# A change to a kernel

A Trainium2 kernel in Tile. Each change is traced through the code before it is run; then its result is given, and at the end why.

## The inputs

The reference program's inputs, by name, type and shape:

~~~text
x: float32 [64, 1024, 14, 14]
L0_conv_w1: float32 [256, 1024, 1, 1]
L0_conv_b1: float32 [256]
L0_conv_g1: float32 [256]
L0_conv_be1: float32 [256]
L0_conv_w2: float32 [256, 256, 3, 3]
L0_conv_b2: float32 [256]
L0_conv_g2: float32 [256]
L0_conv_be2: float32 [256]
L0_conv_w3: float32 [1024, 256, 1, 1]
L0_conv_b3: float32 [1024]
L0_conv_g3: float32 [1024]
L0_conv_be3: float32 [1024]
L0_conv_residual_scale: float32 [1]
L1_conv_w1: float32 [256, 1024, 1, 1]
L1_conv_b1: float32 [256]
L1_conv_g1: float32 [256]
L1_conv_be1: float32 [256]
L1_conv_w2: float32 [256, 256, 3, 3]
L1_conv_b2: float32 [256]
L1_conv_g2: float32 [256]
L1_conv_be2: float32 [256]
L1_conv_w3: float32 [1024, 256, 1, 1]
L1_conv_b3: float32 [1024]
L1_conv_g3: float32 [1024]
L1_conv_be3: float32 [1024]
L1_conv_residual_scale: float32 [1]
~~~

## The kernel

This version passes the check below. Parts that the changes do not touch are left out, as marked.

~~~python
import itertools
from contextlib import ExitStack
from functools import partial
import concourse.bass as bass
import concourse.tile as tile
from concourse import masks, mybir
from concourse._compat import with_exitstack
FP = mybir.dt.float32
AF = mybir.ActivationFunctionType
ALU = mybir.AluOpType
P = 128
N, C, H, W = 64, 1024, 14, 14
HW = H * W
M = 256
CS = C // P
MS = M // P
G = 2
T = N // G
PX = G * HW
WH = W // 2
EPS = 1e-5
NPX = N * HW
CH = 2
NZT = 6
FIRST, LAST = 12, 1
RUN = 3 * P
STEP = 4 * RUN
STEPS = (NPX - (FIRST + LAST) * CH * P) // STEP
LAG = 14
GI = 8
NG = N // GI
GPX = GI * HW
RT, NF = 4, 6
LINE = GI * W
BUFS = dict(ua=3, ub=3, t=2, r=4, sums=3, diffs=4, v=3, ls=3, f=2)
PARTS = 5
FOUR = 0, 2, 3, 4, 5
NKS = [4 if i in FOUR else 5 for i in range(NF)]
NK = max(NKS)
D1D2, D0, D3, D1, D2 = range(5)
SUM, DIFF, D0M2, D3M1 = range(4)
ODD, EVEN = range(2)
COLUMNS = "odd", "even"
B1, G1, BE1, B2, G2, BE2 = (MS * i for i in range(6))
B3, G3, BE3 = (6 * MS + CS * i for i in range(3))
RS = 6 * MS + 3 * CS
NPAR = RS + 1
@with_exitstack
def bottlenecks(ctx: ExitStack, tc: tile.TileContext, x, w1s, w2s, w3s, pars, out):
    nc = tc.nc
    keep = ctx.enter_context(tc.tile_pool(name="keep", bufs=1))
    small = ctx.enter_context(tc.tile_pool(name="small", bufs=2))
    dram = ctx.enter_context(tc.tile_pool(name="dram", bufs=1, space=bass.MemoryType.DRAM))
    y_all = keep.tile([P, MS, NPX], FP, tag="y", name="y")
    y_grp = y_all.rearrange("p s (g h l) -> p s g h l", g=NG, h=H)
    mids = [dram.tile([P, CS * PX], FP, tag=f"mid{t}", name=f"mid{t}") for t in range(T)]
    us = [
        [dram.tile([P, MS, MS, NKS[i], P], FP, tag=f"u{b}_{i}", name=f"u{b}_{i}") for i in range(NF)]
        for b in range(2)
    ]
    def two(t, s):
        j = t % (GI // G)
        return y_grp[:, s, t // (GI // G), :, j * G * W : (j + 1) * G * W]
    class Psum:
        def __init__(self, scope, cycle, **bufs):
            self.pool = scope.enter_context(tc.tile_pool(name="psum", bufs=1, space=bass.MemoryType.PSUM))
            self.cycle, self.bufs = itertools.cycle(cycle), bufs
        def tile(self, n=PX, tag=None):
            tag = tag or next(self.cycle)
            return self.pool.tile([P, 512], FP, tag=tag, name=tag, bufs=self.bufs.get(tag, 1))[:, :n]
    def load_x(pool, b, t, parts=1):
        xt = pool.tile([P, CS, PX], FP, tag="x", name=f"x_{b}_{t}")
        n = CS // parts
        for i in range(parts):
            nc.sync.dma_start(
                out=xt[:, i * n : (i + 1) * n, :].rearrange("p s f -> p (s f)"),
                in_=(x[t] if b == 0 else mids[t])[:, i * n * PX : (i + 1) * n * PX],
            )
        return xt
    def load_w1(pool, b, queue):
        w = pool.tile([P, MS, 2, CS // 2, P], FP, tag="w1", name=f"w1_{b}")
        for h in range(2):
            for o in range(MS):
                queue.dma_start(out=w[:, o, h], in_=w1s[b][:, o, h])
        return w
    def sums_tile(pool, n):
        return pool.tile([P, n, 4 * CS // 2 * P], FP, tag="ws", name="ws")
    def combine(a, s):
        s = s.rearrange("p (i s m) -> p i s m", i=4, m=P)
        s = [s[:, i] for i in range(4)]
        tc.keep_in_program_order(nc.vector.tensor_add(s[0], a[1][0], a[1][1]))
        nc.vector.tensor_sub(s[1], s[0], a[0][0])
        tc.keep_in_program_order(nc.vector.tensor_sub(s[2], a[0][0], a[1][0]))
        nc.vector.tensor_sub(s[3], a[0][1], s[1])
        return a, s
    def combine_w1(w, s):
        return combine([[w[:, o, h] for h in range(2)] for o in range(MS)], s)
    def combine_w3(w, s):
        n = CS // 2
        return combine([[w[:, k, o * n : (o + 1) * n] for k in range(MS)] for o in range(2)], s)
    def load_w3(pool, b):
        w = pool.tile([P, MS, CS, P], FP, tag="w3", name=f"w3_{b}")
        nc.sync.dma_start(out=w, in_=w3s[b])
        return w
    def matmul(*args, **kw):
        tc.keep_in_program_order(nc.tensor.matmul(*args, **kw))
    def filters(eng, b, s, o, spare, pinned=False):
        first, second = spare
        w, n = 3 * P, NK * P
        g = first[:, : 3 * w].rearrange("p (r m) -> p r m", r=3)
        even, quad = first[:, 3 * w : 4 * w], first[:, 4 * w : 5 * w]
        rest, twice = first[:, 5 * w + n :], second[:, 4 * n : 4 * n + w]
        nc.sync.dma_start(out=g, in_=w2s[b][:, s, o])
        yield
        def scaled(to, v, by):
            eng.tensor_scalar(to, v, by, None, ALU.mult)
        ins = eng.tensor_tensor(even, g[:, 0], g[:, 2], ALU.add)
        if pinned:
            tc.keep_in_program_order(ins)
        scaled(quad, g[:, 2], 4.0)
        eng.tensor_tensor(quad, quad, g[:, 0], ALU.add)
        scaled(twice, g[:, 1], 2.0)
        parts = {
            0: (g[:, 0], None, None, 1.0 / 4),
            1: (even, g[:, 1], ALU.add, -1.0 / 6),
            2: (even, g[:, 1], ALU.subtract, -1.0 / 6),
            3: (quad, twice, ALU.add, 1.0 / 24),
            4: (quad, twice, ALU.subtract, 1.0 / 24),
            5: (g[:, 2], None, None, 1.0),
        }
        for i, (row, more, op, by) in parts.items():
            u = second[:, (i - 1) * n :] if more is not None else first[:, 3 * w :][:, (2 * w if i == 0 else 0) :]
            u = u[:, : NKS[i] * P].rearrange("p (k m) -> p k m", k=NKS[i])
            if more is not None:
                v = rest[:, :w]
                eng.tensor_tensor(v, row, more, op)
                row = v
            if i in FOUR:
                r0, r1, r2 = (row[:, k * P : (k + 1) * P] for k in range(3))
                ends = rest[:, w : w + P]
                eng.tensor_tensor(ends, r0, r2, ALU.add)
                eng.tensor_tensor(u[:, SUM], ends, r1, ALU.add)
                eng.tensor_tensor(u[:, DIFF], ends, r1, ALU.subtract)
                scaled(u[:, SUM : DIFF + 1], u[:, SUM : DIFF + 1], 0.5 * by)
                scaled(u[:, D0M2], r0, -by)
                scaled(u[:, D3M1], r2, by)
            else:
                row = row.rearrange("p (k m) -> p k m", k=3)
                scaled(u[:, D0 : D3 + 1], row[:, 0::2], by)
                scaled(u[:, D1D2], row[:, 1], by)
                eng.tensor_tensor(
                    u[:, D1 : D2 + 1], u[:, D0 : D3 + 1], u[:, D1D2 : D1D2 + 1].to_broadcast([P, 2, P]), ALU.subtract
                )
            nc.gpsimd.dma_start(out=us[b][i][:, s, o], in_=u)
            yield
    class Seven:
        def bank(self, tag):
            return self.psum.tile(self.n, self.prefix + tag)
        def p1(self):
            self.y = self.bank("y")
            yield from self.product(self.y, self.a[0][0], self.b[0][0], True)
            self.after1()
        def p2(self):
            self.x = self.bank("x")
            yield from self.product(self.x, self.a[0][1], self.b[1][0], True)
            self.after2()
        def p3(self):
            yield from self.product(self.p, self.s[3], self.b[1][1], False)
            self.after3()
        def p4(self):
            yield from self.product(self.y, self.a[1][1], self.t4, False)
            self.after4()
        def p5(self):
            self.p = self.bank("p")
            yield from self.product(self.p, self.s[0], self.t1, True)
            self.after5()
        def p6(self):
            yield from self.product(self.y, self.s[1], self.t2, False)
            self.after6()
        def p7(self):
            yield from self.product(self.y, self.s[2], self.t3, False)
            self.after7()
        def last(self):
            yield from self.p3()
            yield from self.p4()
    def stream(items):
        before = None
        for now in items:
            yield from now.p1()
            if before is not None:
                yield from before.last()
            yield from now.p6()
            if before is not None:
                before.end()
            yield from now.p2()
            yield from now.p5()
            yield from now.p7()
            before = now
        yield from before.last()
        before.end()
    def act(*args, **kw):
        tc.keep_in_program_order(nc.scalar.activation(*args, **kw))
    class Conv1(Seven):
        prefix = "a"
        def __init__(self, psum, pool, xs, ts, w1, par, stats):
            self.psum, self.pool, self.ts, self.par, self.stats = psum, pool, ts, par, stats
            self.a, self.s = w1
            self.n = n = len(xs) * PX // 2
            px = [slice(0, n)] * 2 if len(xs) == 2 else [slice(0, n), slice(n, 2 * n)]
            self.b = [
                [xt[:, h * CS // 2 : (h + 1) * CS // 2, p] for xt, p in zip((xs[0], xs[-1]), px)] for h in range(2)
            ]
        def sum(self, i):
            return self.pool.tile([P, CS // 2, self.n], FP, tag=f"at{i}", name=f"at{i}")
        def product(self, bank, w, b, start):
            n = CS // 2
            for i in range(n):
                matmul(bank, w[:, i, :], b[:, i, :], start=start and i == 0, stop=i == n - 1, skip_group_check=True)
                yield
        def saved(self, tag):
            v = self.pool.tile([P, self.n], FP, tag=tag, name=tag)
            act(v, self.y, AF.Copy)
            return v
        def last(self):
            yield from self.p4()
            yield from self.p3()
        def end(self):
            if self.ts[-1] == T - 1 - len(self.ts):
                summarize(self.stats, T // 2 - 1, T - len(self.ts), PX)
        def result(self, o, i, bank, more=None):
            bias = self.par[:, B1 + o : B1 + o + 1]
            if len(self.ts) == 2:
                y = whole = two(self.ts[i], o)
            else:
                whole = two(self.ts[0], o)
                y = whole[:, i * H // 2 : (i + 1) * H // 2]
            ps, more = (v and v.rearrange("p (h l) -> p h l", l=G * W) for v in (bank, more))
            if more is None:
                act(y, ps, AF.Identity, bias=bias)
            else:
                nc.vector.scalar_tensor_tensor(y, ps, bias, more, ALU.add, ALU.add)
            if len(self.ts) == 2 or o != i:
                nc.vector.bn_stats(self.stats[:, o, self.ts[i % len(self.ts)], :], whole)
        def after1(self):
            self.u1 = self.saved("au1")
            self.t1, self.t2, self.t3 = (self.sum(i) for i in range(1, 4))
            nc.vector.tensor_sub(self.t3, self.b[1][1], self.b[0][1])
            nc.vector.tensor_add(self.t2, self.t3, self.b[0][0])
            nc.vector.tensor_sub(self.t1, self.b[0][1], self.b[0][0])
        def after2(self):
            self.result(0, 0, self.x, self.u1)
        def after3(self):
            self.result(0, 1, self.p, self.u2)
        def after4(self):
            self.result(1, 0, self.y)
        def after5(self):
            pass
        def after6(self):
            self.u2 = self.saved("au2")
            self.t4 = self.sum(4)
            nc.vector.tensor_sub(self.t4, self.b[1][0], self.t2)
        def after7(self):
            self.result(1, 1, self.p, self.saved("au3"))
    def column_sums(pool, ys, n):
        sums = []
        for i in range(4):
            v = pool.tile([P, n], FP, tag=f"ct{i}", name=f"ct{i}", bufs=2 if i > 1 else 1)
            sums.append(v.rearrange("p (h l) -> p h l", l=G * W))
        t1, t2, t3, t4 = sums
        nc.vector.tensor_sub(t3, ys[1][1], ys[0][1])
        nc.vector.tensor_add(t2, t3, ys[0][0])
        nc.vector.tensor_sub(t1, ys[0][1], ys[0][0])
        nc.vector.tensor_sub(t4, ys[1][0], t2)
        return sums
    class Conv3(Seven):
        prefix = "c"
        def __init__(self, psum, pool, xt, q, n, ys, sums, w3, aff, to):
            self.psum, self.pool, self.xt, self.n = psum, pool, xt, n
            self.o, self.to = (q, q + CS // 2), to
            (a, s), (self.scale, self.shift) = w3, aff
            self.a, self.s = [[w[:, q] for w in row] for row in a], [w[:, q] for w in s]
            self.b, (self.t1, self.t2, self.t3, self.t4) = ys, sums
            self.u12 = pool.tile([P, 2 * n], FP, tag="cu12", name="cu12", bufs=2)
        def product(self, bank, w, b, start):
            matmul(
                bank.rearrange("p (h l) -> p h l", l=G * W), w, b, start=start, stop=True, skip_group_check=True
            )
            yield
        def saved(self, v, row):
            o = self.o[row]
            act(v, self.y, AF.Identity, scale=self.scale[:, o : o + 1])
            return v
        def part(self, row, i):
            return self.xt[:, self.o[row], i * self.n : (i + 1) * self.n]
        def add(self, row, i, bank):
            o, v = self.o[row], self.part(row, i)
            nc.vector.scalar_tensor_tensor(v, bank, self.scale[:, o : o + 1], v, ALU.mult, ALU.add)
        def relu(self, row):
            o = self.o[row]
            v = self.xt[:, o, :]
            act(v, v, AF.Relu, bias=self.shift[:, o : o + 1])
        def after1(self):
            self.saved(self.u12[:, : self.n], 0)
        def after6(self):
            self.saved(self.u12[:, self.n :], 0)
        def after2(self):
            self.add(0, 0, self.x)
        def after5(self):
            self.add(1, 1, self.p)
        def after7(self):
            u3 = self.saved(self.pool.tile([P, self.n], FP, tag="cu3", name="cu3", bufs=2), 1)
            nc.gpsimd.tensor_add(self.part(1, 1), self.part(1, 1), u3)
        def after3(self):
            self.add(0, 1, self.p)
            v = self.xt[:, self.o[0], :]
            nc.gpsimd.tensor_add(v, v, self.u12)
        def after4(self):
            self.add(1, 0, self.y)
        def end(self):
            for row in range(2):
                self.relu(row)
            if self.to is not None:
                nc.scalar.dma_start(out=self.to, in_=self.xt.rearrange("p s f -> p (s f)"))
    class Conv3Pair(Conv3):
        def part(self, row, i):
            return self.xt[i][:, self.o[row], :]
        def after3(self):
            self.add(0, 1, self.p)
            for i in range(2):
                v = self.part(0, i)
                nc.gpsimd.tensor_add(v, v, self.u12[:, i * self.n : (i + 1) * self.n])
        def end(self):
            for i in range(2):
                o, v = self.o[0], self.part(0, i)
                act(v, v, AF.Relu, bias=self.shift[:, o : o + 1])
        def go_out(self):
            for i in range(2):
                o, v = self.o[1], self.part(1, i)
                tc.keep_in_program_order(
                    nc.vector.tensor_scalar(v, v, self.shift[:, o : o + 1], 0.0, ALU.add, ALU.max)
                )
            q, step = self.o[0], CS // 2
            for i in range(2):
                nc.sync.dma_start(
                    out=self.to[i].rearrange("p (s f) -> p s f", s=CS)[:, q::step, :], in_=self.xt[i][:, q::step, :]
                )
    def plain_conv1(psum, t, xt, a, par, stats):
        banks = [psum.tile() for o in range(MS)]
        for h in range(2):
            for o, ps in enumerate(banks):
                for s in range(CS // 2):
                    matmul(ps, a[o][h][:, s], xt[:, h * CS // 2 + s], start=h + s == 0, stop=h + s == CS // 2)
        for o, ps in enumerate(banks):
            y = two(t, o)
            nc.scalar.activation(
                y, ps.rearrange("p (h l) -> p h l", h=H), AF.Identity, bias=par[:, B1 + o : B1 + o + 1]
            )
            nc.vector.bn_stats(stats[:, o, t, :], y)
    def norm(s, y, aff, act=nc.scalar.activation):
        scale, shift = aff
        act(y, y, AF.Relu, bias=shift[:, s : s + 1], scale=scale[:, s : s + 1])
    def norm_vector(s, y, aff):
        scale, shift = aff
        nc.vector.tensor_scalar(y, y, scale[:, s : s + 1], shift[:, s : s + 1], ALU.mult, ALU.add)
        nc.vector.tensor_scalar(y, y, 0.0, None, ALU.max)
    def conv2(psum, pool, b, par, aff, stats):
        order = (1, 2), (3, 4), (NF - 1, 0)
        pairs = [(g, p) for g in range(NG) for p in order]
        each = list(itertools.product(range(MS), range(MS)))
        for tag in COLUMNS * 2:
            n = MS * RT * GI * WH
            matmul(psum.tile(n, tag), ident, ident[:, :1].to_broadcast([P, n]), start=True, stop=True)
        full = RT - 1
        moments = small.tile([P, MS, 2, NG - 2], FP, tag="moments", name="moments")
        center = small.tile([P, MS], FP, tag="center", name="center")
        first_stats = pool.tile([P, MS, PARTS, nc.vector.BN_STATS_DIM], FP, tag="first_stats", name="first_stats")
        idle = pool.tile([P, GPX], FP, tag="idle", name="idle")
        def rows(g, s, k, first, end):
            return y_grp[:, s, g, 4 * first + k - 1 : 4 * end + k - 4 : 4, :]
        def new(tag, tiles=RT):
            v = pool.tile([P, MS * RT * LINE], FP, tag=tag, name=tag, bufs=BUFS.get(tag, 1))
            return v[:, : MS * tiles * LINE].rearrange("p (s r l) -> p s r l", s=MS, r=tiles)
        def last(to, g, k, by, s=slice(0, MS)):
            nc.scalar.activation(to[:, s, RT - 1, :], y_grp[:, s, g, 4 * (RT - 1) + k - 1, :], AF.Copy, scale=by)
        def stt(to, a, by, c):
            nc.vector.scalar_tensor_tensor(to, a, by, c, ALU.mult, ALU.add)
        def combine(g, pair, between=None):
            ra, rb = (new("r", full if pair[0] == 3 else RT) for i in range(2))
            def ready(i, r):
                lines = (full if i in (3, 4) else RT) * GI
                r = r.rearrange("p s r (i w) -> p s (r i) w", i=GI)
                def half(tag):
                    return pool.tile([P, MS, RT * GI, WH], FP, tag=tag, name=tag, bufs=BUFS[tag])[:, :, :lines]
                sums, diffs = half("sums"), None
                nc.vector.tensor_add(sums, r[:, :, :, WH:], r[:, :, :, :WH])
                if i in FOUR:
                    diffs = half("diffs")
                    nc.gpsimd.tensor_sub(diffs, r[:, :, :, :WH], r[:, :, :, WH:])
                    v = pool.tile([P, MS * RT * GI * W], FP, tag="v", name="v", bufs=BUFS["v"])
# ... lines 400 to 409 left out
                for tag, a, e in (("ua", 0, 1), ("ub", 1, NKS[i])):
                    n = MS * MS * (NK - 1 if a else 1) * P
                    v = pool.tile([P, n], FP, tag=tag, name=tag, bufs=BUFS[tag])
# ... lines 413 to 457 left out
        class Products:
            def __init__(self, i, lines, r, sums, diffs, u, first):
                self.i, self.lines, self.n = i, lines, lines * WH
                self.r, self.sums, self.diffs, self.u, self.first = r, sums, diffs, u, first
                self.four = i in FOUR
            def bank(self, tag):
                return psum.tile(MS * self.n, tag).rearrange("p (o n) -> p o n", o=MS)
            def filter(self, s, o, k):
                return self.u[1][:, s, o, k - 1] if k else self.u[0][:, s, o, 0]
            def whole(self, tag, k, v):
                to = self.bank(tag)
                for o, s in each:
                    matmul(
                        to[:, o], self.filter(s, o, k), v[:, s].rearrange("p l c -> p (l c)"),
                        start=(s == 0), stop=(s == MS - 1),
                    )
                return to
            def biased(self, to, m):
                for v in to:
                    if self.i == 1:
                        for o in range(MS):
                            nc.scalar.activation(v[:, o], m[:, o], AF.Identity, bias=par[:, B2 + o : B2 + o + 1])
                    else:
                        nc.scalar.activation(v, m, AF.Copy)
            def later(self, k, v, op):
                l = self.whole("l", k, v)
                ls = pool.tile([P, MS * RT * GI * WH], FP, tag="ls", name="ls", bufs=BUFS["ls"])
                self.ls, self.op = ls[:, : MS * self.n].rearrange("p (o n) -> p o n", o=MS), op
                self.biased([self.ls], l)
            def start(self):
                self.ls = None
                self.banks = {q: self.bank(COLUMNS[q]) for q in (EVEN, ODD)}
                if not self.first:
                    self.biased(self.banks.values(), self.whole("m", 0, self.sums))
            def middle(self):
                if self.four:
                    self.later(DIFF, self.diffs, ALU.subtract)
# ... lines 495 to 516 left out
            def column(self, q, v=None):
                v = self.banks[q] if v is None else v
                return v.rearrange("p o (l c) -> p (o l) c", c=WH)
            def add(self, q, to, v):
                nc.vector.tensor_tensor(to, v, self.column(q, self.ls), ALU.add if q == EVEN else self.op)
        def half(f, q):
            return f.rearrange("p o r (i q c) -> p q (o r i) c", i=GI, q=2)[:, q]
        def outputs(c):
            f = new("f", c.lines // GI)
            for q in c.banks:
                c.add(q, half(f, q), c.column(q))
            return f
        def finish():
# ... lines 530 to 532 left out
                def stat(k, lines):
                    if to is not None:
                        for o in range(MS):
                            nc.vector.bn_stats(to[:, o, k, :], lines[:, o])
# ... lines 537 to 584 left out
            yield
        def entry(half, count, mean, var):
            to = stats[:, :, 0, 3 * half : 3 * half + 3]
            nc.vector.memset(to[:, :, 0], float(count))
            nc.vector.tensor_copy(to[:, :, 1], mean)
            nc.vector.tensor_scalar(to[:, :, 2], var, float(count), None, ALU.mult)
        def begin():
            mv = small.tile([P, MS, nc.vector.BN_AGGR_DIM], FP, tag="mv_first", name="mv_first")
            for o in range(MS):
                nc.vector.bn_aggr(mv[:, o, :], first_stats[:, o].rearrange("p t f -> p (t f)"))
            nc.vector.tensor_scalar(center, mv[:, :, 0], -1.0, None, ALU.mult)
            entry(0, GPX, mv[:, :, 0], mv[:, :, 1])
        def moment(g, o, k):
            act(
                idle, y_all[:, o, g * GPX : (g + 1) * GPX], (AF.Identity, AF.Square)[k], bias=center[:, o : o + 1],
                accum_out=moments[:, o, k, g - 1 : g],
            )
        def merge():
            n = GPX * (NG - 2)
            m = small.tile([P, MS, 2], FP, tag="m12", name="m12")
            for o in range(MS):
                nc.vector.tensor_reduce(m[:, o], moments[:, o], mybir.AxisListType.X, ALU.add)
            nc.vector.tensor_scalar(m, m, 1.0 / n, None, ALU.mult)
            var = small.tile([P, MS], FP, tag="m12var", name="m12var")
            nc.vector.tensor_mul(var, m[:, :, 0], m[:, :, 0])
            nc.vector.tensor_sub(var, m[:, :, 1], var)
            nc.vector.tensor_sub(m[:, :, 0], m[:, :, 0], center)
            entry(1, n, m[:, :, 0], var)
        top = 8
        norm(0, y_grp[:, 0, 0], aff)
        norm_vector(1, y_grp[:, 1, 0, :top], aff)
        def items():
            for g, pair in pairs:
                first = (g, pair) == pairs[0]
                for item in combine(g, pair, partial(norm, 1, y_grp[:, 1, 0, top:], aff) if first else None):
                    yield item
        def long_work(g, k):
            if g + 1 < NG and k in (1, 2):
                norm(k - 1, y_grp[:, k - 1, g + 1], aff, act)
                return
            i = (0, None, None, 1, 2, 3)[k] if g + 1 < NG else k
            if g > 1 and i < 4:
                moment(g - 1, i // 2, i % 2)
# ... lines 628 to 647 left out
    def conv3(psum, t, o, w3):
        ps = psum.tile()
        for s in range(MS):
            matmul(
                ps.rearrange("p (h l) -> p h l", h=H), w3[:, s, o, :], two(t, s), start=(s == 0), stop=(s == MS - 1)
            )
        return ps
    def gram(psum, pool, homes, aff, less, beside):
        g0, g1 = psum.tile(M + 1, "cp"), psum.tile(P + 1, "ap")
        zts = [pool.tile([P, CH, M + 1], FP, tag=f"zt{i}", name=f"zt{i}") for i in range(NZT)]
# ... lines 658 to 667 left out
        def spread(k):
            x = homes[k % 2][:, : MS * STEP].rearrange("p (s j f) -> p s j f", s=MS, j=4)
            for i, j in itertools.product(range(4), range(4)):
                queue = nc.gpsimd if (4 * i + j) % 8 in (2, 5, 7) else nc.sync
                a = start + k * STEP + i * RUN
                queue.dma_start(out=x[32 * i : 32 * i + 32, :, j], in_=y_all[32 * j : 32 * j + 32, :, a : a + RUN])
            return x.rearrange("p s j f -> p (s j) f")
        def by_tensor(a):
            tp = psum.tile(CH * M)
# ... lines 677 to 687 left out
        def by_vector(x, i):
            zt = next(zts)
            tc.keep_in_program_order(
                nc.vector.transpose(
                    zt[:, :, :M].rearrange("p b (n c) -> p b n c", c=32),
                    x[:, :, i * CH * 32 : (i + 1) * CH * 32].rearrange("p n (b r) -> p b n r", r=32),
                )
            )
            return zt
        def pairs():
            for i in range(FIRST):
                yield by_tensor(i * CH * P)
            for k in range(STEPS):
                x = ready.pop(0)
                for i in range(RUN // (CH * 32)):
                    yield by_vector(x, i)
                if k + 2 < STEPS:
                    ready.append(spread(k + 2))
            for i in range(LAST):
                yield by_tensor(NPX - (LAST - i) * CH * P)
        ready = [spread(k) for k in range(2)]
        total = NPX // (CH * P)
        before = None
        for k, zt in enumerate(itertools.chain(pairs(), (None,))):
            if before is not None:
                for c in range(CH):
                    first, last = k == 1 and c == 0, k == total and c == CH - 1
                    matmul(g0, before[:, c, 0:P], before[:, c, :], start=first, stop=last)
                    matmul(g1, before[:, c, P:M], before[:, c, P:], start=first, stop=last)
            before = zt
            if k in beside:
                beside[k]()
        return g0, g1
    def conv3_stats(psum, one, grams, w3, mv):
        g0p, g1p = grams
        g0 = one.tile([P, M + 1], FP, tag="g0", name="g0")
        g1 = one.tile([P, P + 1], FP, tag="g1", name="g1")
        off = one.tile([P, P], FP, tag="goff", name="goff")
        nc.vector.tensor_scalar(g0, g0p, 1.0 / NPX, None, ALU.mult)
        nc.scalar.activation(g1, g1p, AF.Copy, scale=1.0 / NPX)
        nc.vector.tensor_scalar(off, g0[:, P:M], 2.0, None, ALU.mult)
        means = g0[:, M:], g1[:, P:]
        quad = psum.tile(2 * CS, "ax").rearrange("p (o k) -> p o k", k=2)
        ones = one.tile([P, 1], FP, tag="ones", name="ones")
        nc.vector.memset(ones, 1.0)
        half = CS // 2
        q = one.tile([P, MS, C], FP, tag="q", name="q")
        for h in range(2):
            cols = slice(h * half, (h + 1) * half)
            t0, t1 = psum.tile(half * P), psum.tile(half * P)
            matmul(t0, g0[:, 0:P], w3[:, 0, cols, :], start=True, stop=True)
            matmul(t1, off, w3[:, 0, cols, :], start=True, stop=False)
            matmul(t1, g1[:, 0:P], w3[:, 1, cols, :], start=False, stop=True)
            qs = [q[:, s, h * half * P : (h + 1) * half * P] for s in range(MS)]
            for s, t in ((0, t0), (1, t1)):
                nc.vector.tensor_mul(qs[s], t, w3[:, s, cols, :].rearrange("p o c -> p (o c)"))
            nc.vector.tensor_add(qs[0], qs[0], qs[1])
        for o in range(CS):
            for s in range(MS):
                matmul(quad[:, o, 0:1], w3[:, s, o, :], means[s], start=(s == 0), stop=(s == MS - 1))
        for o in range(CS):
            matmul(quad[:, o, 1:2], q[:, 0, o * P : (o + 1) * P], ones, start=True, stop=True)
        nc.vector.tensor_copy(mv, quad)
        sq = small.tile([P, CS], FP, tag="sq", name="sq")
        nc.vector.tensor_mul(sq, mv[:, :, 0], mv[:, :, 0])
        nc.vector.tensor_sub(mv[:, :, 1], mv[:, :, 1], sq)
    def residual(psum, xt, b, t, w3, aff, made=()):
        scale, shift = aff
        to = mids[t] if b == 0 else out[t]
        step = 2 if b == 1 and t == T - 1 else CS
        for o in range(CS):
            ps = made[o] if o < len(made) else conv3(psum, t, o, w3)
            v = xt[:, o, :]
            nc.vector.scalar_tensor_tensor(v, ps, scale[:, o : o + 1], v, ALU.mult, ALU.add)
            nc.scalar.activation(v, v, AF.Relu, bias=shift[:, o : o + 1])
            if (o + 1) % step == 0:
                queue = nc.gpsimd if step == CS else nc.sync
                queue.dma_start(
                    out=to[:, (o + 1 - step) * PX : (o + 1) * PX],
                    in_=xt[:, o + 1 - step : o + 1, :].rearrange("p s f -> p (s f)"),
                )
    def final(psum, pool, xpool, xs, a, w3, aff):
        units = []
        def pairs():
            for t in range(1, T - 1, 2):
                ys = [[two(t + i, s) for i in range(2)] for s in range(MS)]
                sums = column_sums(pool, ys, PX)
                for q in range(CS // 2):
                    units.append(Conv3Pair(psum, pool, xs[t : t + 2], q, PX, ys, sums, w3, aff, out[t : t + 2]))
                    yield units[-1]
                    while len(units) > 2:
                        units.pop(0).go_out()
                    if q == 1:
                        for i in range(len(xs), min(t + 5, T)):
                            xs.append(load_x(xpool, 1, i))
        for _ in stream(pairs()):
            pass
        for unit in units:
            unit.go_out()
        residual(psum, xs[T - 1], 1, T - 1, a, aff)
    def fused(psum, pool, xpool, xs, w1, w3, aff, par, stats):
        def last_convs():
            for t in range(1, T):
                if t + 1 < T:
                    xs.append(load_x(xpool, 0, t + 1))
                ys = [[two(t, s)[:, i * H // 2 : (i + 1) * H // 2] for i in range(2)] for s in range(MS)]
                n = PX // 2
                sums = column_sums(pool, ys, n)
                for q in range(CS // 2):
                    yield Conv3(psum, pool, xs[t], q, n, ys, sums, w3, aff, mids[t] if q == CS // 2 - 1 else None)
        def first_convs():
            for t in range(T):
                yield Conv1(psum, pool, xs[t : t + 1], (t,), w1, par, stats)
        a, c = stream(first_convs()), stream(last_convs())
        for i in range(LAG):
            next(c)
        while True:
            more = next(a, "end"), next(c, "end")
            if more == ("end", "end"):
                break
    def stats_tile(n, name):
        return keep.tile([P, n, T, nc.vector.BN_STATS_DIM], FP, tag=f"stats{n}", name=name)
    def summarize(stats, half, end, count):
        n = stats.shape[1]
        mv = small.tile([P, n, 2, nc.vector.BN_AGGR_DIM], FP, tag=f"part{n}", name="part")
        bounds = 0, half, end
# ... lines 814 to 818 left out
        for h in range(2):
            to, c = stats[:, :, end - 1, 3 * h : 3 * h + 3], float(count * (bounds[h + 1] - bounds[h]))
            nc.vector.memset(to[:, :, 0:1], c)
            nc.vector.tensor_copy(to[:, :, 1:2], mv[:, :, h, 0:1])
            nc.vector.tensor_scalar(to[:, :, 2:3], mv[:, :, h, 1:2], c, None, ALU.mult)
    def aggregate(stats, first):
        n = stats.shape[1]
        mv = small.tile([P, n, nc.vector.BN_AGGR_DIM], FP, tag=f"mv{n}", name="mv")
        for o in range(n):
            nc.vector.bn_aggr(mv[:, o, :], stats[:, o, first:, :].rearrange("p t f -> p (t f)"))
        return mv
    def affine(mv, n, par, g, be, conv_bias=None):
        def tl(name):
            return small.tile([P, n], FP, tag=f"{name}{n}", name=name)
        v, sd, r, q = tl("v"), tl("sd"), tl("r"), tl("q")
        nc.scalar.activation(sd, mv[:, :, 1], AF.Sqrt, bias=eps)
        nc.vector.tensor_scalar(v, mv[:, :, 1], EPS, None, ALU.add)
        nc.vector.reciprocal(r, sd)
        nc.vector.tensor_mul(q, r, v)
        nc.vector.scalar_tensor_tensor(q, q, -0.5, r, ALU.mult, ALU.mult)
        nc.vector.scalar_tensor_tensor(r, q, 1.5, r, ALU.add, ALU.mult)
        scale, shift = tl("scale"), tl("shift")
        nc.vector.tensor_mul(scale, r, par[:, g : g + n])
        if conv_bias is None:
            off = mv[:, :, 0]
        else:
            off = tl("off")
            bias = par[:, conv_bias : conv_bias + n]
            nc.vector.tensor_add(off, mv[:, :, 0], bias)
            nc.vector.tensor_sub(off, off, bias)
        nc.vector.scalar_tensor_tensor(shift, off, -1.0, scale, ALU.mult, ALU.mult)
        nc.vector.tensor_add(shift, shift, par[:, be : be + n])
        return scale, shift
    def softplus(par):
        a = par[:, RS : RS + 1]
        def tl(name):
            return small.tile([P, 1], FP, tag=name, name=name)
        u, w, l, d, z = tl("u"), tl("w"), tl("l"), tl("d"), tl("z")
        nc.vector.tensor_scalar(u, a, -1.0, None, ALU.mult)
        nc.vector.tensor_tensor(u, u, a, ALU.min)
        nc.scalar.activation(u, u, AF.Exp)
        nc.vector.tensor_scalar(w, u, 1.0, None, ALU.add)
        nc.scalar.activation(l, w, AF.Ln)
        nc.vector.tensor_scalar(d, w, 1.0, None, ALU.subtract)
        nc.vector.tensor_scalar(z, d, 0.0, None, ALU.is_equal)
        nc.vector.tensor_add(d, d, z)
# ... lines 865 to 872 left out
    ident = keep.tile([P, P], FP, tag="ident", name="ident")
    eps = keep.tile([P, 1], FP, tag="eps", name="eps")
# ... lines 875 to 877 left out
    with tc.tile_pool(name="first", bufs=1) as one, tc.tile_pool(
        name="first_x", bufs=4
    ) as xpool, ExitStack() as scope:
        psum = Psum(scope, ["ps"], ps=4, ay=2)
        w1 = load_w1(one, 0, nc.scalar)
        pair = [load_x(xpool, 0, t, 4 if t == 0 else 2) for t in range(2)]
        for b in range(2):
            p = keep.tile([P, NPAR], FP, tag=f"par{b}", name=f"par{b}")
            nc.scalar.dma_start(out=p, in_=pars[b][:, :NPAR])
            par.append(p)
        masks.make_identity(nc, ident)
        w1 = combine_w1(w1, sums_tile(one, 1)[:, 0])
        for t, xt in enumerate(pair):
            plain_conv1(psum, t, xt, w1[0], par[0], stats1)
        spare = [y_all[:, i, NPX - CS * PX :] for i in range(MS)]
        pieces = [(0, 0, 0), (0, 0, 1), (0, 1, 0), (0, 1, 1), (1, 0, 0), (1, 0, 1)]
        work = itertools.chain.from_iterable(filters(nc.vector, *piece, spare) for piece in pieces)
        total, free = (1 + NF) * len(pieces), T // 2 - 1 - CS // MS
        def items():
            for i, t in enumerate(range(2, T, 2)):
                xs = [load_x(xpool, 0, t + i) for i in range(2)]
                yield Conv1(psum, one, xs, (t, t + 1), w1, par[0], stats1)
                if i < free:
                    for _ in itertools.islice(work, total * (i + 1) // free - total * i // free):
                        pass
        for _ in stream(items()):
            pass
    for b in range(2):
        pb = par[b]
        sp = softplus(pb)
        minus_c = keep.tile([P, MS], FP, tag="minus_c", name="minus_c")
        nc.vector.tensor_scalar(minus_c, pb[:, BE2 : BE2 + MS], 0.0, -1.0, ALU.max, ALU.mult)
        aff = affine(aggregate(stats1, T - 3 + b), MS, pb, G1, BE1)
        stats2 = keep.tile([P, MS, 1 + PARTS, nc.vector.BN_STATS_DIM], FP, tag="stats2", name=f"stats2_{b}")
        with tc.tile_pool(name=f"conv2_{b}", bufs=1) as pool, ExitStack() as scope:
            conv2(Psum(scope, ["l"], l=2, m=2, odd=2, even=2), pool, b, pb, aff, stats2)
        with tc.tile_pool(name=f"last_{b}", bufs=1) as one, tc.tile_pool(
            name=f"last_x_{b}", bufs=4 if b == 0 else 5
        ) as xpool:
            w3 = load_w3(one, b)
            if b == 0:
                w1 = load_w1(one, b + 1, nc.sync)
            aff = affine(aggregate(stats2, 0), MS, pb, G2, BE2)
            with ExitStack() as scope:
                if b == 0:
                    psum = Psum(scope, ["cy", "ay", "cx", "cy", "ay"], cy=2, ay=2)
                else:
                    psum = Psum(scope, ["cy", "cx"], cy=2, cx=2, cp=2)
                with tc.tile_pool(name=f"gram_{b}", bufs=1) as pool:
                    def less(k, y):
                        if b == 0 and y.shape[-1] == GPX:
                            nc.scalar.activation(y, y, AF.Identity, bias=minus_c[:, k : k + 1])
                        else:
                            nc.vector.tensor_scalar(y, y, minus_c[:, k : k + 1], None, ALU.add)
                    def x_tile(name):
                        return xpool.tile([P, CS * PX], FP, tag="x", name=name)
                    ws = sums_tile(one, 2 - b)
                    homes = [x_tile("home") if b else ws.rearrange("p i n -> p (i n)"), x_tile("home")]
                    weights = []
                    def combined():
                        if b == 0:
                            weights.append(combine_w1(w1, ws[:, 1]))
                        weights.append(combine_w3(w3, ws[:, 0]))
                    beside = {FIRST + STEPS * RUN // (CH * 32): combined}
                    if b == 0:
                        second = x_tile("spare")
                        work = [filters(nc.vector, 1, 1, o, (x_tile("spare"), second), pinned=True) for o in range(MS)]
                        for piece in work:
                            next(piece)
                        work = itertools.chain.from_iterable(work)
                        beside.update({1 + 3 * i: partial(next, work) for i in range(MS * NF)})
                    grams = gram(psum, pool, homes, aff, less, beside)
                    made = [conv3(psum, 0, o, w3) for o in range(2)]
                    mv3 = small.tile([P, CS, nc.vector.BN_AGGR_DIM], FP, tag="mv3", name="mv3")
                    conv3_stats(psum, pool, grams, w3, mv3)
                aff = affine(mv3, CS, pb, G3, BE3, conv_bias=B3)
                for a in aff:
                    nc.vector.tensor_scalar(a, a, sp, None, ALU.mult)
                xs = [load_x(xpool, b, t) for t in range(2 if b == 0 else 5)]
                residual(psum, xs[0], b, 0, w3, aff, made)
                with tc.tile_pool(name=f"rest_{b}", bufs=1) as pool:
                    if b == 1:
                        final(psum, pool, xpool, xs, w3, *weights, aff)
                        return
                    stats1 = stats_tile(MS, f"stats1_{b + 1}")
                    fused(psum, pool, xpool, xs, *weights, aff, par[b + 1], stats1)
def kernel(**inputs):
# ... lines 965 to 967 left out
    def packed(b):
        def get(name):
            return np.asarray(inputs[f"L{b}_conv_{name}"])
        cols = [get(n).reshape(P, MS) for n in ("b1", "g1", "be1", "b2", "g2", "be2")]
        cols += [get(n).reshape(P, CS) for n in ("b3", "g3", "be3")]
        cols.append(np.broadcast_to(get("residual_scale").reshape(1, 1), (P, 1)))
        w1 = get("w1").reshape(P, MS, P, CS).transpose(2, 3, 1, 0)
        w1 = w1.reshape(P, 2, CS // 2, MS, P).transpose(0, 3, 1, 2, 4)
        w2 = get("w2").reshape(P, MS, P, MS, 3, 3).transpose(2, 3, 4, 5, 1, 0)
        w2 = w2.transpose(0, 1, 4, 2, 3, 5).reshape(P, MS, MS, 3, 3 * P)
        w3 = get("w3").reshape(P, CS, P, MS).transpose(2, 3, 1, 0)
        return {f"w1_{b}": w1, f"w2_{b}": w2, f"w3_{b}": w3, f"par_{b}": np.concatenate(cols, axis=1)}
    x = np.asarray(inputs["x"]).reshape(T, G, P, CS, H, WH, 2)[..., ::-1].transpose(0, 2, 3, 4, 1, 6, 5)
    arrays = {"x": x.reshape(T, P, CS * PX), **packed(0), **packed(1)}
    arrays = {f"in_{k}": np.ascontiguousarray(v) for k, v in arrays.items()}
    nc = bacc.Bacc("TRN2", target_bir_lowering=False, num_devices=1)
    aps = {
        k: nc.dram_tensor(k, v.shape, mybir.dt.from_np(v.dtype), kind="ExternalInput").ap()
        for k, v in arrays.items()
    }
    out = nc.dram_tensor("out", (T, P, CS * PX), FP, kind="ExternalOutput").ap()
# ... lines 989 to 996 left out
~~~

## The check

Each version is built for the chip and then run in the instruction-level simulator with its race detector on. The run must end, and the outputs must be finite and agree with the reference within bounds. A version can fail by a data race, a semaphore race, a deadlock, NaN or inf, wrong values, a read of memory that it has not written, or a refusal by the build. The simulator fills memory that was never written with NaN and refuses most reads of bytes that still belong to an earlier tile. Tile gives a tile its slot at its first write; tiles of one tag take their slots in the order in which the code first writes them, while other ready work may be reordered; a deadlock over slots is found when the kernel is built.

## Change 1, to the kernel above

~~~diff
--- before.py
+++ after.py
@@ -22,7 +22,7 @@
 NPX = N * HW
 CH = 2
 NZT = 6
-FIRST, LAST = 12, 1
+FIRST, LAST = 5, 2
 RUN = 3 * P
 STEP = 4 * RUN
 STEPS = (NPX - (FIRST + LAST) * CH * P) // STEP
@@ -37,6 +37,7 @@
 FOUR = 0, 2, 3, 4, 5
 NKS = [4 if i in FOUR else 5 for i in range(NF)]
 NK = max(NKS)
+FSTEPS = 11
 D1D2, D0, D3, D1, D2 = range(5)
 SUM, DIFF, D0M2, D3M1 = range(4)
 ODD, EVEN = range(2)
@@ -104,54 +105,73 @@
         return w
     def matmul(*args, **kw):
         tc.keep_in_program_order(nc.tensor.matmul(*args, **kw))
-    def filters(eng, b, s, o, spare, pinned=False):
+    def filters(pieces, spare):
         first, second = spare
-        w, n = 3 * P, NK * P
-        g = first[:, : 3 * w].rearrange("p (r m) -> p r m", r=3)
-        even, quad = first[:, 3 * w : 4 * w], first[:, 4 * w : 5 * w]
-        rest, twice = first[:, 5 * w + n :], second[:, 4 * n : 4 * n + w]
-        nc.sync.dma_start(out=g, in_=w2s[b][:, s, o])
-        yield
-        def scaled(to, v, by):
-            eng.tensor_scalar(to, v, by, None, ALU.mult)
-        ins = eng.tensor_tensor(even, g[:, 0], g[:, 2], ALU.add)
-        if pinned:
+        n, w = 4 * P, 3 * P
+        def view(v, a, k):
+            return v[:, a * P : (a + k) * P].rearrange("p (k m) -> p k m", m=P)
+        rows = first[:, : 3 * n].rearrange("p (r k m) -> p r k m", r=3, m=P)
+        c2, c4, c3 = (view(first, 12 + 4 * i, 4) for i in range(3))
+        c1 = view(second, 18, 5)
+        loads = []
+        def load(piece):
+            b, s, o = piece
+            g = second[:, len(loads) % 2 * 3 * w :][:, : 3 * w]
+            nc.sync.dma_start(out=g.rearrange("p (r m) -> p r m", r=3), in_=w2s[b][:, s, o])
+            loads.append(g.rearrange("p (r k m) -> p r k m", r=3, m=P))
+        def run(ins):
             tc.keep_in_program_order(ins)
-        scaled(quad, g[:, 2], 4.0)
-        eng.tensor_tensor(quad, quad, g[:, 0], ALU.add)
-        scaled(twice, g[:, 1], 2.0)
-        parts = {
-            0: (g[:, 0], None, None, 1.0 / 4),
-            1: (even, g[:, 1], ALU.add, -1.0 / 6),
-            2: (even, g[:, 1], ALU.subtract, -1.0 / 6),
-            3: (quad, twice, ALU.add, 1.0 / 24),
-            4: (quad, twice, ALU.subtract, 1.0 / 24),
-            5: (g[:, 2], None, None, 1.0),
-        }
-        for i, (row, more, op, by) in parts.items():
-            u = second[:, (i - 1) * n :] if more is not None else first[:, 3 * w :][:, (2 * w if i == 0 else 0) :]
-            u = u[:, : NKS[i] * P].rearrange("p (k m) -> p k m", k=NKS[i])
-            if more is not None:
-                v = rest[:, :w]
-                eng.tensor_tensor(v, row, more, op)
-                row = v
-            if i in FOUR:
-                r0, r1, r2 = (row[:, k * P : (k + 1) * P] for k in range(3))
-                ends = rest[:, w : w + P]
-                eng.tensor_tensor(ends, r0, r2, ALU.add)
-                eng.tensor_tensor(u[:, SUM], ends, r1, ALU.add)
-                eng.tensor_tensor(u[:, DIFF], ends, r1, ALU.subtract)
-                scaled(u[:, SUM : DIFF + 1], u[:, SUM : DIFF + 1], 0.5 * by)
-                scaled(u[:, D0M2], r0, -by)
-                scaled(u[:, D3M1], r2, by)
-            else:
-                row = row.rearrange("p (k m) -> p k m", k=3)
-                scaled(u[:, D0 : D3 + 1], row[:, 0::2], by)
-                scaled(u[:, D1D2], row[:, 1], by)
-                eng.tensor_tensor(
-                    u[:, D1 : D2 + 1], u[:, D0 : D3 + 1], u[:, D1D2 : D1D2 + 1].to_broadcast([P, 2, P]), ALU.subtract
-                )
-            nc.gpsimd.dma_start(out=us[b][i][:, s, o], in_=u)
+        def sums(to, a, b, op):
+            run(nc.vector.tensor_tensor(to, a, b, op))
+        def sums_with(to, a, by, b):
+            run(nc.vector.scalar_tensor_tensor(to, a, by, b, ALU.mult, ALU.add))
+        load(pieces[0])
+        for piece, following in itertools.zip_longest(pieces, pieces[1:]):
+            b, s, o = piece
+            g = loads[-1]
+            def scaled(v, by):
+                act(v, v, AF.Copy, scale=by)
+            def out(i, u, a=0):
+                nc.gpsimd.dma_start(out=us[b][i][:, s, o, a : a + u.shape[1]], in_=u)
+            act(rows[:, :, D0M2], g[:, :, 0], AF.Copy, scale=-2.0)
+            act(rows[:, :, D3M1], g[:, :, 2], AF.Copy, scale=2.0)
+            sums(rows[:, :, SUM], g[:, :, 0], g[:, :, 2], ALU.add)
+            yield
+            sums(rows[:, :, DIFF], rows[:, :, SUM], g[:, :, 1], ALU.subtract)
+            yield
+            sums(rows[:, :, SUM], rows[:, :, SUM], g[:, :, 1], ALU.add)
+            if following is not None:
+                load(following)
+            yield
+            r0, r1, r2 = (rows[:, i] for i in range(3))
+            sums(c2, r0, r2, ALU.add)
+            yield
+            sums_with(c4, r2, 4.0, r0)
+            scaled(r0, 1.0 / 8)
+            out(0, r0)
+            yield
+            sums(c2, c2, r1, ALU.subtract)
+            scaled(r2, 1.0 / 2)
+            out(5, r2)
+            yield
+            sums_with(c3, r1, 2.0, c4)
+            scaled(c2, -1.0 / 12)
+            out(2, c2)
+            yield
+            sums_with(c4, r1, -2.0, c4)
+            scaled(c3, 1.0 / 48)
+            out(3, c3)
+            yield
+            sums(g[:, 0], g[:, 0], g[:, 2], ALU.add)
+            scaled(c4, 1.0 / 48)
+            out(4, c4)
+            yield
+            sums(c1[:, :3], g[:, 0], g[:, 1], ALU.add)
+            yield
+            sums(c1[:, 3:], c1[:, 0:3:2], c1[:, 1:2].to_broadcast([P, 2, P]), ALU.subtract)
+            scaled(c1, -1.0 / 6)
+            for to, a, e in ((D0, 0, 1), (D1D2, 1, 2), (D3, 2, 5)):
+                out(1, c1[:, a:e], to)
             yield
     class Seven:
         def bank(self, tag):
@@ -183,18 +203,24 @@
         def last(self):
             yield from self.p3()
             yield from self.p4()
-    def stream(items):
+    def stream(items, beside=lambda: None):
         before = None
         for now in items:
             yield from now.p1()
             if before is not None:
+                beside()
                 yield from before.last()
+                beside()
             yield from now.p6()
             if before is not None:
                 before.end()
+            beside()
             yield from now.p2()
+            beside()
             yield from now.p5()
+            beside()
             yield from now.p7()
+            beside()
             before = now
         yield from before.last()
         before.end()
@@ -890,17 +916,18 @@
         for t, xt in enumerate(pair):
             plain_conv1(psum, t, xt, w1[0], par[0], stats1)
         spare = [y_all[:, i, NPX - CS * PX :] for i in range(MS)]
-        pieces = [(0, 0, 0), (0, 0, 1), (0, 1, 0), (0, 1, 1), (1, 0, 0), (1, 0, 1)]
-        work = itertools.chain.from_iterable(filters(nc.vector, *piece, spare) for piece in pieces)
-        total, free = (1 + NF) * len(pieces), T // 2 - 1 - CS // MS
+        pieces = list(itertools.product(range(2), range(MS), range(MS)))
+        work = filters(pieces, spare)
+        total, calls, count = FSTEPS * len(pieces), 6 * (T // 2 - 1 - CS // MS), itertools.count(1)
+        def beside():
+            i = next(count)
+            for _ in itertools.islice(work, total * i // calls - total * (i - 1) // calls):
+                pass
         def items():
-            for i, t in enumerate(range(2, T, 2)):
+            for t in range(2, T, 2):
                 xs = [load_x(xpool, 0, t + i) for i in range(2)]
                 yield Conv1(psum, one, xs, (t, t + 1), w1, par[0], stats1)
-                if i < free:
-                    for _ in itertools.islice(work, total * (i + 1) // free - total * i // free):
-                        pass
-        for _ in stream(items()):
+        for _ in stream(items(), beside):
             pass
     for b in range(2):
         pb = par[b]
@@ -925,10 +952,7 @@
                     psum = Psum(scope, ["cy", "cx"], cy=2, cx=2, cp=2)
                 with tc.tile_pool(name=f"gram_{b}", bufs=1) as pool:
                     def less(k, y):
-                        if b == 0 and y.shape[-1] == GPX:
-                            nc.scalar.activation(y, y, AF.Identity, bias=minus_c[:, k : k + 1])
-                        else:
-                            nc.vector.tensor_scalar(y, y, minus_c[:, k : k + 1], None, ALU.add)
+                        nc.vector.tensor_scalar(y, y, minus_c[:, k : k + 1], None, ALU.add)
                     def x_tile(name):
                         return xpool.tile([P, CS * PX], FP, tag="x", name=name)
                     ws = sums_tile(one, 2 - b)
@@ -939,13 +963,6 @@
                             weights.append(combine_w1(w1, ws[:, 1]))
                         weights.append(combine_w3(w3, ws[:, 0]))
                     beside = {FIRST + STEPS * RUN // (CH * 32): combined}
-                    if b == 0:
-                        second = x_tile("spare")
-                        work = [filters(nc.vector, 1, 1, o, (x_tile("spare"), second), pinned=True) for o in range(MS)]
-                        for piece in work:
-                            next(piece)
-                        work = itertools.chain.from_iterable(work)
-                        beside.update({1 + 3 * i: partial(next, work) for i in range(MS * NF)})
                     grams = gram(psum, pool, homes, aff, less, beside)
                     made = [conv3(psum, 0, o, w3) for o in range(2)]
                     mv3 = small.tile([P, CS, nc.vector.BN_AGGR_DIM], FP, tag="mv3", name="mv3")
~~~

### Trace

**Step 1. The hunks in order.**
- `FIRST, LAST` goes from 12, 1 to 5, 2. This alters `STEPS`, the number of `by_tensor` calls and so the draws from `Psum.cycle` in `gram`, the `spread` columns and the key of `combined`.
- `FSTEPS = 11` is a new constant.
- `filters` is rewritten as one generator over pieces. It uses `y_all` scratch (`first`, `second`), pinned Vector and Scalar work, sync loads and gpsimd stores to `us`.
- `stream` gains `beside` calls between products.
- The first phase now has eight pieces spread over those calls.
- `less` is always on Vector.
- The two remaining pieces in `gram` and their two x slots are removed.

**Step 2. Scratch bounds.** `spare` gives two areas of CS*PX = 3136 columns, which is 24.5 blocks of 128.
- In `first`, `rows` takes blocks 0-11, c2 12-15, c4 16-19 and c3 20-23, ending at 3072.
- In `second`, the g buffers take 0-8 and 9-17, and c1 takes 18-22.

Nothing overlaps or runs out of bounds.

**Step 3. Filter values.** The column transform gives SUM = k0+k1+k2, DIFF = k0+k2-k1, -2·k0 and 2·k2. This is twice the old unscaled form.
- Row 0 by 1/8 equals the old 0.5·1/4, and -2/8 = -1/4.
- Row 5 by 1/2 matches the old factor of 1.
- c2 = r0+r2-r1 by -1/12 matches part 2.
- c3 = 4r2+r0+2r1 by 1/48 matches part 3, and c4 with -2r1 matches part 4.
- For part 1, c1 holds k0, k1, k2, k0-k1, k2-k1. The stores send block 0 to D0 = 1, block 1 to D1D2 = 0 and blocks 2-4 to positions 2-4, which are D3, D1, D2.

Is any row scaled before its last reader? r0 is scaled after c2 and c4 are formed. r2 is scaled after c4, and r1 never is. c4 is scaled after its second `sums_with`. The values agree.

**Step 4. Is the work finished before y lands in the scratch?** The scratch starts at column 9408 = 6·1568, so groups 6 and 7 use it, that is t ≥ 24. That is item 11 of `range(2, T, 2)`. There are 11 yields per piece, so total = 88, and calls = 6·(16-1-4) = 66. Item 0 makes 4 calls and items 1-10 make 60. Item 11 makes 2 around `before.last()`, reaching 66. At call 66, 88·66//66 = 88 steps are done. Item 11's first write to y is in `after2`, later in the code. `last` of item 10 writes t = 22, 23, which is group 5. Later calls ask an exhausted generator through `islice`, which just ends. All eight `(b, s, o)` blocks of `us` are written, so removing the gram pieces leaves no hole.

**Step 5. Operands and engines of the new work.** `act` is defined after `filters` but before it runs. The new operations are SBUF fp32 `activation` with immediate scale, `tensor_tensor` and `scalar_tensor_tensor`, forms of which already appear here. Each load uses the g buffer whose last reader comes earlier in the code, and the first load precedes the first piece. The added pinned operations wait only on earlier code, so this part forms no cycle.

**Step 6. Gram geometry.** STEPS = (12544 - 7·256)//1536 = 10752/1536 = 7 exactly. The pairs are 5 + 7·6 + 2 = 49 = `total`. The last pieces start at 12032 and 12288. Homes alternate for k = 0..6, and 3072 columns fit in 4096 and in 3136. `combined` fires at k = 5+42 = 47, after the transpose of k = 46 is traced, so its overwriting of `ws` follows every reader. The setting of `start` and the calls of `less` are in lines left out.

**Step 7. PSUM tags drawn from the cycle, b = 0.** The pool is `Psum(scope, ["cy", "ay", "cx", "cy", "ay"], cy=2, ay=2)`. `self.bufs.get(tag, 1)` gives `cx` a single slot. `g0` and `g1` name `cp` and `ap` themselves, and `quad` names `ax`. The printed line of `by_tensor` draws one tile, `tp = psum.tile(CH * M)`, which is a whole bank of 512.

Old version: 13 draws use indices 0-12. `made` takes index 13 = cy and 14 = ay. `conv3_stats` takes 15 = cy, 16 = ay, 17 = cx, 18 = cy. `made` holds one of two slots in each of cy and ay, and the other slot recycles. cx is free.

New version: 5+2 = 7 draws use indices 0-6. `made[0]` takes index 7, 7 mod 5 = 2, tag cx. `made[1]` takes 8, tag cy. In `conv3_stats` for h = 0, t0 takes 9 = ay and t1 takes 10 = cy. For h = 1, t0 takes 11 = ay and t1 takes 12, 12 mod 5 = 2, tag cx.

**Step 8. Can the cx slot be free by then?** `made[0]` was written by `conv3(psum, 0, o, w3)` before `conv3_stats`. Its only reader is in `residual`: `nc.vector.scalar_tensor_tensor(v, ps, scale[:, o : o + 1], v, ...)`. That `scale` comes from `affine(mv3, ...)`, and `mv3` from `nc.vector.tensor_copy(mv, quad)`. `quad[:, o, 1:2]` multiplies `q`, whose upper half comes from `nc.vector.tensor_mul(qs[s], t, ...)` with t = t1 of h = 1. So t1 needs the cx slot, the slot needs the residual read, and the read needs t1. This is a closed loop.

Could reordering help, with t1 taking cx before `made[0]`? Tiles of one tag are first written in code order, and the matmuls are pinned by `keep_in_program_order`. Neither allows it.

**Step 9. Could unseen draws shift the index?** `by_tensor` has lines left out. One 512-column tile already holds both 128-pixel blocks of a pair, and the printed code shows one draw. The result rests on that count.

**Step 10. The other block.** For b = 1 the cycle is cy, cx with two slots each. After 7 draws, `made` takes cx and cy, and the stats alternate cx, cy, cx, cy through the second slots. This closes without a cycle.

**Step 11. Weighing.** The filter rewrite, its deadline of exactly 66 calls and the gram pixel count hold. The shorter run of tensor transposes moves `made[0]` onto the single-slot tag cx, which `conv3_stats` needs again before `made[0]` can be read. The forecast is a slot deadlock, met when the kernel is built, on every schedule.

Verdict before the run: it deadlocks (chance of passing: 6 in 100).

### Result

The version deadlocked.

~~~text
DeadlockException: Deadlock detected!
Tile x_0_4_4558 (needed by I-4559, InstDMACopy from kernel.py::76) is waiting for a slot of tag 'x' of pool 'last_x_0' (bufs=4); all of that tag's slots are held by x_0_0_4237, x_0_1_4239, x_0_2_4280, x_0_3_4404.
Tile cx_4181 (needed by I-4183, InstMatmult from kernel.py::107) is waiting for a slot of tag 'cx' (without tag= or offset=, a tile's tag is its name) of pool 'psum' (bufs=1); all of that tag's slots are held by cx_4155.
If the tiles on a line above must be live at the same time, raise bufs= for their tag or give some of them another tag.
  line 1006, in kernel: with tile.TileContext(nc) as tc:
~~~

## Trying a fix

Steps 7 and 8 found this: `cx_4155` is `made[0]`, and `cx_4181`, waiting at kernel.py::107, is the second `t1`. The line for `x_0_4_4558` is the backlog behind `residual`. The repair must keep `made` off single-slot tags, whatever number of tiles `gram` draws.

~~~diff
--- before.py
+++ after.py
@@ -948,5 +948,5 @@
             with ExitStack() as scope:
                 if b == 0:
-                    psum = Psum(scope, ["cy", "ay", "cx", "cy", "ay"], cy=2, ay=2)
+                    psum = Psum(scope, ["cy", "ay"], cy=2, ay=2)
                 else:
                     psum = Psum(scope, ["cy", "cx"], cy=2, cx=2, cp=2)
~~~

Two consecutive draws for `made` now hold one slot each of `cy` and `ay`; the four in `conv3_stats` alternate through the other slots, each freed by a `tensor_mul`. This holds at either parity. `Conv3` still names `cx`, so the total stays eight banks. `residual` reads both `made` tiles before it needs their slots. The remaining risk is a fault the deadlock hid, above all how left-out lines apply `less` for the smaller `FIRST`. Chance of passing: 85 in 100.

The patched version passed the check.

The pass confirms that the slot loop is gone and that nothing behind it fails; the patched version was not run on a chip. The patch cures the fault for the check, but `gram` now rotates over four banks, without `cx`. Reordering to `["ay", "cx", "cy", "ay", "cy"]` would keep five; no run tested it. "The repair must keep `made` off single-slot tags" is too strong: one that `conv3_stats` never draws would do.

## Why change 1 failed

The rule that decides the case is the stated slot order, with the pinned matmuls in the code: a tag's tiles are first written in code order, and a slot is freed only after its tile's last reader. The original 13 draws protected these lines: they gave `made` the tags `cy` and `ay`, with two slots each, and left `cx` free for `conv3_stats`.

On a chip. The build stops while the instructions are being ordered, so no program exists and nothing reaches a chip.

The trace in hindsight. The forecast was right. Steps 7 and 8 decided it.

Step 1 has one false count: "their two x slots are removed". The removed code calls `x_tile("spare")` once for `second` and once per `o in range(MS)`, so three slots.

Step 9 rested on the left-out lines of `by_tensor` with one draw per call. The deadlock agrees with that count; the pass of the patched version does not test it, since two alternating tags close at any count. The filter values, the deadline of 66 calls and the operands in steps 2 to 5 are not settled by the failing build. The patched version keeps that code, so its pass supports them in the simulator.

To carry over. When a change alters how many tiles are drawn from a cycled list of PSUM tags, recompute the tag of every later draw, and check that tiles held for a late reader do not fill every slot of a tag that the reader's own inputs need.
